# A change to a kernel

A Trainium2 kernel in raw Bass for eight cores. Each change is traced through the code before it is run; then its result is given, and at the end why.

## The inputs

From the reference program:

~~~python
kernel_name = 'mk_conv_preact_d2_conv_nchw2048_r2_bb03f7'
~~~

The reference program's inputs, by name, type and shape, before any split over the cores:

~~~text
x: float32 [4, 1024, 32, 32]
L0_conv_w_hw: float32 [32, 32, 1, 1]
L0_conv_b_hw: float32 [32]
L0_conv_gn_w: float32 [32]
L0_conv_gn_b: float32 [32]
L0_conv_w_b1: float32 [32, 32, 3, 3]
L0_conv_b_b1: float32 [32]
L0_conv_a_b1: float32 [1]
L0_conv_w_b2: float32 [32, 32, 3, 3]
L0_conv_b_b2: float32 [32]
L0_conv_a_b2: float32 [1]
L0_conv_w_cat: float32 [32, 64, 1, 1]
L0_conv_b_cat: float32 [32]
L1_conv_w_hw: float32 [32, 32, 1, 1]
L1_conv_b_hw: float32 [32]
L1_conv_gn_w: float32 [32]
L1_conv_gn_b: float32 [32]
L1_conv_w_b1: float32 [32, 32, 3, 3]
L1_conv_b_b1: float32 [32]
L1_conv_a_b1: float32 [1]
L1_conv_w_b2: float32 [32, 32, 3, 3]
L1_conv_b_b2: float32 [32]
L1_conv_a_b2: float32 [1]
L1_conv_w_cat: float32 [32, 64, 1, 1]
L1_conv_b_cat: float32 [32]
~~~

## The kernel

This version passes the check below. Parts that the changes do not touch are left out, as marked.

~~~python
from contextlib import ExitStack
import numpy as np
import concourse.bass as bass
from concourse import mybir
from concourse.alu_op_type import AluOpType as ALU
ACT = mybir.ActivationFunctionType
F32 = mybir.dt.float32
F16 = mybir.dt.float16
BF16 = mybir.dt.bfloat16
I32 = mybir.dt.int32
AX = mybir.AxisListType
CORES = 8
P = 128
B, CH, H, W = 4, 1024, 32, 32
CG = 32
G = P // CG
NPIX = H * W
TILES = B * CH // P // CORES
EPS = 1e-5
LAYERS = 2
LAST = LAYERS * TILES - 1
GX = 256
SHIFTS = (-1, 0, 1, 3)
PITCH = W + 2
LEAD = 2
SLOTS = H + 1
PADDED = LEAD + SLOTS * PITCH + 2
CONV_BASE = (0, -1)
CONV_DX = ((-1, 0, 1), (-2, 0, 2))
CONV_BLOCKS = ((0, 1, 2, None), (0, None, 1, 2))
HALF = NPIX // 2
HROWS = H // 2
VEC = ("b_hw", "gn_w", "gn_b", "b_b1", "b_b2", "b_cat", "a_b1", "a_b2")
NV = len(VEC)
C_CONV = NV
N_SMALL = C_CONV + 2 * 3 * CG
C_CATN = 0
C_CATT = 2 * P
N_CAT = 4 * P
REPS = 3
HLS = 3
class Inst:
    def __init__(self, n):
        self.n = n
    def __add__(self, d):
        return Inst(self.n + d)
    def __sub__(self, d):
        return Inst(self.n - d)
    @property
    def live(self):
        return 0 <= self.n <= LAST
    @property
    def layer(self):
        return self.n // TILES
    @property
    def parity(self):
        return self.n % 2
    @property
    def tile(self):
        return self.n % TILES
    @property
    def before(self):
        return Inst(self.n - TILES)
    @property
    def after(self):
        return Inst(self.n + TILES)
    def done(self, per=1):
        return (self.n + 1) * per
    @property
    def whole(self):
        return [(self.n + 1, slice(0, NPIX))]
    @property
    def parts(self):
        if self.n < LAST:
            return self.whole
        return [(self.n + 1 + i, slice(i * HALF, (i + 1) * HALF)) for i in range(2)]
def half(stage, i):
    def on_half(n):
        stage(n, n.parts[i:i + 1])
    return on_half
def run_steps(prologue, order, epilogue):
    ahead = set()
    for stage, n in prologue:
        stage(Inst(n))
        ahead.add((stage, n))
    for n in range(LAST):
        for stage, offset in order:
            if Inst(n + offset).live and (stage, n + offset) not in ahead:
                stage(Inst(n + offset))
    for stage, offset in epilogue:
        stage(Inst(LAST + offset))
def build(nc, x_in, par_in, hw_in, cat_in, out):
    with ExitStack() as ctx:
        def sb(name, shape, dt=F32):
            return ctx.enter_context(nc.sbuf_tensor(name, shape, dt))
        def psum(name, shape):
            return ctx.enter_context(nc.psum_tensor(name, shape, F32))
        sems = {}
        def sem(name):
            if name not in sems:
                sems[name] = ctx.enter_context(nc.semaphore(name))
            return sems[name]
# ... lines 103 to 112 left out
        def col(name, la, k=None):
            return single[name][:, la:la + 1] if k is None else pair[name][:, la, k:k + 1]
# ... lines 115 to 117 left out
        ones_blk = sb("ones_blk", [P, P])
        half_blk = sb("half_blk", [P, P])
        ones_all = sb("ones_all", [P, P])
# ... lines 121 to 124 left out
        v_blk = sb("v_blk", [P, LAYERS, P])
        v12_blk = sb("v12_blk", [P, LAYERS, P])
        v12_hi = sb("v12_hi", [P, LAYERS, P], F16)
# ... lines 128 to 139 left out
        rep = [sb(f"rep{i}", [P, G, 2, PADDED], F16) for i in range(REPS)]
# ... lines 141 to 148 left out
        thw = [sb(f"thw{i}", [P, 2 * H]) for i in range(4)]
# ... lines 150 to 154 left out
        SM = {}
        def sm(name, n, width=1):
            if name not in SM:
                SM[name] = (sum(w for _, w in SM.values()), width)
            at, w = SM[name]
            assert at + w <= 48
            return small[:, n.n % 4, at:at + w]
        keep = sb("keep", [P, TILES])
        mt = sb("mt", [P, TILES])
        zps = [psum(f"zps{k}", [P, NPIX]) for k in range(2)]
        wps = psum("wps", [P, NPIX])
        sps = psum("sps", [P, 512])
        hps = psum("hps", [P, 512])
        LARGEST, LARGEST_CAT, SHARES = slice(0, 2 * LAYERS), slice(4, 4 + LAYERS), slice(8, 8 + 2 * LAYERS)
        LOGIT, KAPPA, HW_OUT = slice(0, 1), slice(4, 5), slice(16, 16 + 2 * H)
        MEAN, VAR = slice(0, 1), slice(1, 2)
        def weights_bank(n):
            return zps[0] if n.n == LAST else wps
        def img(ap):
            return ap.rearrange("p (h w) -> p h w", w=W)
        def need(eng, name, n, per=1):
            if n.live:
                eng.wait_ge(sem(name), n.done(per))
        def need_sums(eng, n):
            if n.layer == 0:
                need(eng, "sx", n)
            else:
                need(eng, "xnew", n.before)
        COPIES = [(g, s) for s in range(len(SHIFTS)) for g in range(G)]
        FIRST_BLOCKS = G * (len(SHIFTS) - 1)
        ACT_SHARE = range(5, 9)
        POOL_SHARE = range(9, FIRST_BLOCKS)
        SP_SHARE = [i for i in range(len(COPIES)) if i not in ACT_SHARE and i not in POOL_SHARE]
        OTHER_COPIES = len(ACT_SHARE) + len(POOL_SHARE)
        def need_first_blocks(eng, n):
            i, uses = n.n % REPS, n.n // REPS + 1
            eng.wait_ge(sem(f"rep{i}"), 16 * (uses * FIRST_BLOCKS - (OTHER_COPIES if i == 0 else 0)))
            if n.n == 0:
                eng.wait_ge(sem("rep_act"), 16 * len(ACT_SHARE))
                eng.wait_ge(sem("rep_pool"), 16 * len(POOL_SHARE))
        def need_last_block(eng, n):
            eng.wait_ge(sem(f"rep_last{n.n % REPS}"), 16 * (n.n // REPS + 1) * G)
        def x_of(n):
            return xin[n.tile] if n.layer == 0 else xmid[n.tile]
        FIRST_HALVES = [(f"load0_{i}", slice(i * HALF, (i + 1) * HALF)) for i in range(2)]
        def need_x(eng, n):
            if n.layer == 0:
                for name in (s for s, _ in FIRST_HALVES) if n.n == 0 else (f"load{n.tile}",):
                    eng.wait_ge(sem(name), 16)
            else:
                need(eng, "xnew", n.before)
        def replicate(eng, n, copies, landed=None):
            need(eng, "l", n)
            need(eng, "z2", n - REPS)
            eng.wait_ge(sem("pads"), HLS + 2 * REPS)
            src, dst = hl[n.n % HLS], rep[n.n % REPS]
            for g, s in (COPIES[i] for i in copies):
                shift = SHIFTS[s]
                r0 = max(0, shift - 1)
                r1 = min(H, H + shift)
                at = LEAD + (r0 - shift + 1) * PITCH
                size = (r1 - r0) * PITCH
                eng.dma_start(
                    dst[s * CG:(s + 1) * CG, g, :, at:at + size],
                    src[g * CG:(g + 1) * CG, :, r0 * PITCH:r0 * PITCH + size],
                ).then_inc(sem(landed or (f"rep_last{n.n % REPS}" if s == len(SHIFTS) - 1 else f"rep{n.n % REPS}")), 16)
        block = ctx.enter_context(nc.Block())
        @block.sync
        def _(sp):
            for half_sem, at in FIRST_HALVES:
                sp.dma_start(xin[0][:, at], x_in[0][:, at]).then_inc(sem(half_sem), 16)
            sp.dma_start(par[:], par_in).then_inc(sem("par"), 16)
            def load(n):
                sp.dma_start(xin[n.tile][:], x_in[n.tile]).then_inc(sem(f"load{n.tile}"), 16)
            def load_matrices(n):
                sp.dma_start(w_hw[:], hw_in).then_inc(sem("w_hw"), 16)
                sp.dma_start(w_cat[:], cat_in).then_inc(sem("w_cat"), 16)
            def replicate_all(n):
                replicate(sp, n, SP_SHARE if n.n == 0 else range(len(COPIES)))
            def store(n):
                if n.layer == 1:
                    for i, (count, at) in enumerate(n.parts):
                        sp.wait_ge(sem("fin"), count - TILES)
                        sp.dma_start(out[n.tile][:, at], yout[n.tile][:, at]).then_inc(sem(f"store{n.tile}_{i}"), 16)
            run_steps([(load, 1), (load_matrices, 0), (replicate_all, 0), (load, 2), (replicate_all, 1), (load, 3)],
                      [(replicate_all, 2), (store, -2)],
                      [(store, -2), (store, -1), (store, 0)])
            for n in range(TILES, LAST + 1):
                for i, _ in enumerate(Inst(n).parts):
                    sp.wait_ge(sem(f"store{n % TILES}_{i}"), 16)
        @block.gpsimd
        def _(pool):
            g = nc.gpsimd
            chain = [0]
            def then(ins):
                chain[0] += 1
                ins.then_inc(sem("setup_pool"), 1)
                pool.wait_ge(sem("setup_pool"), chain[0])
            then(g.memset(ones_blk[:], 0.0))
            for i in range(G):
                at = slice(i * CG, (i + 1) * CG)
                g.memset(ones_blk[at, at], 1.0).then_inc(sem("blocks"), 1)
            pool.wait_ge(sem("blocks"), G)
            g.memset(ones_all[:], 1.0).then_inc(sem("ones_all"), 1)
            g.memset(nums[:, 0:1], -0.5)
            g.memset(nums[:, 1:2], 0.5)
# ... lines 261 to 268 left out
            for i in range(REPS):
                g.memset(rep[i][:, :, :, 0:head], 0.0).then_inc(sem("pads"), 1)
                g.memset(rep[i][:, :, :, tail:PADDED], 0.0).then_inc(sem("pads"), 1)
            def deviation(n):
                need(pool, "veps", n)
                g.tensor_tensor(sm("rs", n, 2), sm("veps", n, 2), nums[:, 0:2], ALU.pow).then_inc(sem("rs"), 1)
                need(pool, "rs", n)
                g.tensor_tensor(sm("nmr", n), sm("negm", n), sm("rs", n, 2)[:, 0:1], ALU.mult).then_inc(sem("nmr"), 1)
            def normalise(n):
                need(pool, "xnew", n - 4)
                need(pool, "wsum", n - 3)
                g.tensor_scalar(gx[n.n % 4][:], x_of(n)[:], sm("negm", n), sm("rs", n, 2)[:, 0:1],
                                ALU.add, ALU.mult).then_inc(sem("gx"), 1)
            def half_scale(n):
                g.tensor_tensor(sm("hr", n), sm("rs", n, 2)[:, 0:1], nums[:, 4:5], ALU.mult).then_inc(sem("hr"), 1)
            def low(n):
                need(pool, "gx", n)
                need(pool, "h", n)
                dst = hl[n.n % HLS][:, :, :].rearrange("p e (h w) -> p e h w", w=PITCH)
                g.tensor_tensor(dst[:, 1, :, 0:W], img(gx[n.n % 4][:]), dst[:, 0, :, 0:W],
                                ALU.subtract).then_inc(sem("l"), 1)
            def replicate_share(n):
                replicate(pool, n, POOL_SHARE, "rep_pool")
            def gate_columns(n):
                need(pool, "thw", n)
                g.tensor_scalar(colp1[n.n % 4][:], thw[n.n % 4][:, H:2 * H], 1.0, 1.0, ALU.add,
                                ALU.mult).then_inc(sem("colp1"), 1)
                need(pool, "colp1", n)
                need(pool, "gate", n - 2)
                need(pool, "gx", n)
                need(pool, "pre_c", n - 2)
                cols = colp1[n.n % 4][:].unsqueeze(1).broadcast_to([P, H, W])
                g.tensor_tensor(img(gate1[n.parity][:]), img(gx[n.n % 4][:]), cols, ALU.mult).then_inc(sem("gate1"), 1)
            def gate_mean(n):
                need(pool, "gate", n)
                g.tensor_tensor(sm("negmu", n), sm("gsum", n), nums[:, 2:3], ALU.mult).then_inc(sem("negmu"), 1)
            def gate_rstd(n):
                need(pool, "sqg", n)
                g.tensor_tensor(sm("vg", n), sm("gsq", n), nums[:, 3:4], ALU.add).then_inc(sem("vg"), 1)
                need(pool, "vg", n)
                g.tensor_tensor(sm("rg", n), sm("vg", n), nums[:, 0:1], ALU.pow).then_inc(sem("rg"), 1)
                need(pool, "rg", n)
                if n.n == 0:
                    pool.wait_ge(sem("bases"), 1)
                g.tensor_tensor(sm("rwv", n), sm("rg", n), col("gn_w_v", n.layer), ALU.mult).then_inc(sem("rwv"), 1)
                g.tensor_tensor(sm("rw", n), sm("rg", n), col("gn_w_n", n.layer), ALU.mult).then_inc(sem("rw"), 1)
                need(pool, "rw", n)
                need(pool, "negmu", n)
                g.tensor_scalar(sm("shift", n), sm("rw", n), sm("negmu", n), vec["gn_b"][n.layer],
                                ALU.mult, ALU.add).then_inc(sem("shift"), 1)
            def totals(n):
                g.tensor_scalar(sm("cx", n), sm("negm", n), float(NPIX), sm("sx", n),
                                ALU.mult, ALU.add).then_inc(sem("cx"), 1)
                need(pool, "cx", n)
                g.tensor_tensor(sm("gsumx", n), sm("cx", n), sm("rs", n, 2)[:, 0:1], ALU.mult).then_inc(sem("gsumx"), 1)
                if n.layer == 0:
                    g.tensor_scalar(keep[:, n.tile:n.tile + 1], sm("negm", n), -2.0 * GX, 0.0,
                                    ALU.mult, ALU.add).then_inc(sem("keep"), 1)
                else:
                    slot = slice(n.tile, n.tile + 1)
                    pool.wait_ge(sem("keep"), n.tile + 1)
                    g.tensor_scalar(mt[:, slot], keep[:, slot], sm("negm", n), 0.5 / GX,
                                    ALU.subtract, ALU.mult).then_inc(sem("mty"), 1)
                g.tensor_scalar(sm("q", n), sm("rs", n, 2)[:, 1:2], 2.0 * GX if n.layer == 0 else 1.0, 1.0,
                                ALU.mult, ALU.add).then_inc(sem("q"), 1)
                need(pool, "gsumx", n)
                if n.n == 0:
                    pool.wait_ge(sem("weights"), 1)
                scales = pair["scale"][:, n.layer]
                g.tensor_tensor(sm("gs", n, 2), scales, sm("gsumx", n).broadcast_to([P, 2]), ALU.mult).then_inc(sem("gs"), 1)
            run_steps([(deviation, 0), (normalise, 0), (half_scale, 0), (replicate_share, 0),
                       (deviation, 1), (normalise, 1), (half_scale, 1), (totals, 0), (gate_columns, 0)],
                      [(gate_mean, 0), (gate_columns, 1), (gate_rstd, 0), (deviation, 2), (half_scale, 2),
                       (totals, 1), (normalise, 2), (low, 2)],
                      [(gate_mean, 0), (gate_rstd, 0)])
        @block.scalar
        def _(act):
            a = nc.scalar
            act.wait_ge(sem("blocks"), G)
            group_mean = 1.0 / (CG * NPIX)
            for blk, value in ((mean_blk, group_mean), (var_blk, group_mean / GX ** 2), (half_blk, 0.5)):
                a.activation(blk[:], ones_blk[:], ACT.Identity, scale=value).then_inc(sem("scaled_blocks"), 1)
            def softmax_gn_b(n):
                act.wait_ge(sem("negbmax"), 1)
                for la in range(LAYERS):
                    a.activation(col("e11", la), vec["gn_b"][la], ACT.Exp, bias=col("negbmax", la)).then_inc(sem("e11"), 1)
                    a.activation(gnb_e[:, la], gnb_all[:, la], ACT.Exp, bias=col("negbmax", la),
                                 accum_out=col("e11sum", la)).then_inc(sem("e11"), 1)
            def replicate_share(n):
                replicate(act, n, ACT_SHARE, "rep_act")
            def scale_cat(n):
                act.wait_ge(sem("w_cat"), 16)
                act.wait_ge(sem("weights"), 1)
                for la in range(LAYERS):
                    for k in range(2):
                        at = C_CATT + k * P
                        a.activation(cat_t[:, la, k], w_cat[:, la, at:at + P], ACT.Identity,
                                     scale=col("unscale", la, k)).then_inc(sem("cat_t"), 1)
            def scale_blocks(n):
                act.wait_ge(sem("bases"), 1)
                for la in range(LAYERS):
                    a.activation(v12_blk[:, la], ones_blk[:], ACT.Identity, scale=col("v12", la)).then_inc(sem("v12_blk"), 1)
                    a.activation(v12_hi[:, la], ones_blk[:], ACT.Identity, scale=col("v12", la)).then_inc(sem("v12_blk"), 1)
                for la in range(LAYERS):
                    a.activation(v_blk[:, la], ones_blk[:], ACT.Identity, scale=col("v_base", la)).then_inc(sem("v_blk"), 1)
            def square_x(n):
                need_x(act, n)
                need(act, "sqx", n - 1)
                if n.n < 2:
                    a.activation(junk[0][:], x_of(n)[:], ACT.Square, bias=x_of(n)[:, 0:1], scale=-1.0,
                                 accum_out=sm("xsq", n)).then_inc(sem("sqx"), 1)
                    return
                need(act, "negm", n)
                a.activation(junk[0][:], x_of(n)[:], ACT.Square, bias=sm("negm", n),
                             accum_out=sm("ssq", n)).then_inc(sem("sqx"), 1)
            def high(n):
                need(act, "nmr", n)
                if (n - HLS).live:
# ... lines 387 to 390 left out
                a.activation(dst[:, 0, :, 0:W], img(x_of(n)[:]), ACT.Identity, bias=sm("nmr", n),
                             scale=sm("rs", n, 2)[:, 0:1]).then_inc(sem("h"), 1)
            def gates(n):
                need(act, "hw", n)
                need(act, "hr", n)
                if n.n == 0:
                    act.wait_ge(sem("scaled_vec"), 1)
                a.activation(thw[n.n % 4][:], sps[:, HW_OUT], ACT.Tanh, bias=col("half_b_hw", n.layer),
                             scale=sm("hr", n)).then_inc(sem("thw"), 1)
            def square_gate(n):
                need(act, "negmu", n)
                need(act, "sqg", n - 1)
                a.activation(junk[1][:], gate[n.parity][:], ACT.Square, bias=sm("negmu", n),
                             accum_out=sm("gsq", n)).then_inc(sem("sqg"), 1)
            def slope_conv(n, k, parts):
                need(act, f"pre{k + 1}", n - 1)
                la = n.layer
                for count, at in parts:
                    act.wait_ge(sem(f"z{k + 1}"), count)
                    a.activation(slope[k][:, at], zps[k][:, at], ACT.Identity, bias=col("slope_b", la, k),
                                 scale=vec[f"a_b{k + 1}"][la]).then_inc(sem(f"slope{k + 1}"), 1)
            def slope1(n):
                slope_conv(n, 0, n.whole)
            def slope2(n, parts=None):
                slope_conv(n, 1, parts or n.parts)
            def exponent(n):
                need(act, "negmax", n)
                a.activation(sm("e", n), lrep[n.n % 4][:, 0:1], ACT.Exp, bias=sm("negmax", n)).then_inc(sem("exp"), 1)
                a.activation(eall[n.n % 4][:], lall[n.n % 4][:], ACT.Exp, bias=sm("negmax", n),
                             accum_out=sm("esum", n)).then_inc(sem("esum"), 1)
            def tanh_weights(n, parts=None):
                need(act, "kap", n)
                for count, at in parts or n.parts:
                    act.wait_ge(sem("w"), count)
                    w = weights_bank(n)[:, at]
                    a.activation(w, w, ACT.Tanh, bias=sm("kap", n),
                                 scale=col("half_tanh", n.layer)).then_inc(sem("tanhw"), 1)
            def final(n, parts=None):
                if n.layer == 1:
                    act.wait_ge(sem("mty"), n.tile + 1)
                    y = yout[n.tile]
                    for count, at in parts or n.parts:
                        act.wait_ge(sem("xnew"), count)
                        a.activation(y[:, at], y[:, at], ACT.Identity, bias=mt[:, n.tile:n.tile + 1], scale=0.5 / GX).then_inc(sem("fin"), 1)
            run_steps([(square_x, 0), (high, 0), (square_x, 1), (replicate_share, 0), (high, 1), (softmax_gn_b, 0),
                       (scale_cat, 0), (gates, 0), (slope1, 0), (square_x, 2), (gates, 1), (square_gate, 0),
                       (scale_blocks, 0)],
                      [(slope2, -1), (square_gate, 0), (gates, 1), (square_x, 2), (exponent, -1),
                       (slope1, 0), (high, 2), (tanh_weights, -1), (final, -1)],
                      [(slope2, -1), (square_gate, 0), (exponent, -1), (slope1, 0), (tanh_weights, -1),
                       (half(slope2, 0), 0), (half(slope2, 1), 0), (final, -1),
                       (exponent, 0), (half(tanh_weights, 0), 0),
                       (half(tanh_weights, 1), 0), (half(final, 0), 0), (half(final, 1), 0)])
        @block.vector
        def _(dve):
            v = nc.vector
            chain = [0]
            def then(ins):
                chain[0] += 1
                ins.then_inc(sem("setup_dve"), 1)
                dve.wait_ge(sem("setup_dve"), chain[0])
# ... lines 452 to 454 left out
            def vec_of(name):
                return par[:, :, VEC.index(name)]
            def largest_conv(la):
                def stage(n):
                    dve.wait_ge(sem("par"), 16)
                    for k in range(2):
                        at = C_CONV + k * 3 * CG
                        v.tensor_reduce(wmax[:, 2 * la + k:2 * la + k + 1], par[:, la, at:at + 3 * CG], AX.X, ALU.max,
                                        apply_absolute_value=True).then_inc(sem("wmax"), 1)
                return stage
            def largest_cat(n):
                dve.wait_ge(sem("w_cat"), 16)
                for la in range(LAYERS):
                    v.tensor_reduce(wmax[:, 2 * LAYERS + la:2 * LAYERS + la + 1], w_cat[:, la, C_CATN:C_CATN + 2 * P], AX.X,
                                    ALU.max, apply_absolute_value=True).then_inc(sem("wmax_cat"), 1)
            def setup_vectors(n):
                then(v.tensor_copy(gnb_rep[:], vec_of("gn_b").unsqueeze(2).broadcast_to([P, LAYERS, CG])))
                for la in range(LAYERS):
                    ins = v.transpose(gnb_all[:, la], gnb_rep[:, la])
                then(ins)
                v.tensor_reduce(single["negbmax"][:], gnb_all[:], AX.X, ALU.max, negate=True).then_inc(sem("negbmax"), 1)
                v.tensor_scalar(single["half_b_hw"][:], vec_of("b_hw"), 0.5, None, ALU.mult).then_inc(sem("scaled_vec"), 1)
                then(v.tensor_scalar(single["gn_w_n"][:], vec_of("gn_w"), float(NPIX) ** 0.5, None, ALU.mult))
            def power_of_two(bound, largest):
                then(v.tensor_scalar(bound, largest, 2.0 ** -20, None, ALU.max))
                then(v.tensor_scalar(bound.bitcast(I32), bound.bitcast(I32), 0x7F800000, None, ALU.bitwise_and))
            def setup_scales(n):
                dve.wait_ge(sem("largest"), 1)
                power_of_two(p2[:, 0:2 * LAYERS], wps[:, LARGEST])
                p2_conv = p2[:, 0:2 * LAYERS].rearrange("p (l k) -> p l k", k=2)
                v.tensor_scalar(unscale, p2_conv, 2.0 ** -14 / GX, None, ALU.mult)
                then(v.reciprocal(scale, p2_conv))
                then(v.tensor_scalar(scale, scale, 2.0 ** 14, None, ALU.mult))
                v.scalar_tensor_tensor(bias, b_conv, float(GX), scale, ALU.mult, ALU.mult)
            def setup_weights(n):
                for la in range(LAYERS):
                    for k in range(2):
                        at = C_CONV + k * 3 * CG
                        ins = v.tensor_scalar(wscaled[:, la, k, :], par[:, la, at:at + 3 * CG], col("scale", la, k), None,
                                              ALU.mult)
# ... lines 495 to 499 left out
                v.tensor_tensor(lo, whole, hi, ALU.subtract).then_inc(sem("weights"), 1)
            def setup_shares(n):
                dve.wait_ge(sem("e11"), 2 * LAYERS)
                then(v.reciprocal(single["x11"][:], single["e11sum"][:]))
                v.tensor_tensor(single["x11"][:], single["x11"][:], single["e11"][:], ALU.mult).then_inc(sem("x11"), 1)
                dve.wait_ge(sem("x11"), 1)
                v.tensor_tensor(single["k0"][:], single["x11"][:], vec_of("b_cat"), ALU.mult)
# ... lines 507 to 511 left out
                dve.wait_ge(sem("v12"), 1)
# ... lines 513 to 521 left out
                v.tensor_tensor(single["v12"][:], whole_v, per_share, ALU.mult)
# ... lines 523 to 529 left out
                v.scalar_tensor_tensor(base, vs_base, float(GX), per_share, ALU.mult, ALU.mult).then_inc(sem("bases"), 1)
            def setup_low_blocks(n):
                dve.wait_ge(sem("bases"), 1)
                dve.wait_ge(sem("v12_blk"), 2 * LAYERS)
                v.tensor_tensor(v12_lo[:], v12_blk[:], v12_hi[:], ALU.subtract).then_inc(sem("consts"), 1)
# ... lines 535 to 546 left out
            def column_sums(n):
                v.tensor_reduce(xs[n.n % 4][:, H:2 * H], x_of(n)[:].rearrange("p (h w) -> p w h", w=W), AX.X,
                                ALU.add).then_inc(sem("xs"), 1)
            def gate_input(n):
                need(dve, "negm", n)
                need(dve, "rows", n)
                need(dve, "xs", n)
                need(dve, "hw", n - 4)
                v.tensor_scalar(hwin[n.n % 4][:], xs[n.n % 4][:], 1.0 / W, sm("negm", n),
                                ALU.mult, ALU.add).then_inc(sem("hwin"), 1)
            def pivot(n):
                need_sums(dve, n)
                first = x_of(n)[:, 0:1]
                v.tensor_scalar(sm("twice", n), first, 2.0, None, ALU.mult).then_inc(sem("twice"), 1)
                v.tensor_scalar(sm("around", n), first, -float(NPIX), sm("sx", n), ALU.mult,
                                ALU.add).then_inc(sem("around"), 1)
            def mean(n):
                need(dve, "m", n)
                need(dve, "gs", n - 4)
                need(dve, "q", n - 4)
                v.tensor_scalar(sm("negm", n), hps[:, MEAN], -1.0, None, ALU.mult).then_inc(sem("negm"), 1)
# ... lines 568 to 580 left out
            def variance(n):
                need(dve, "var", n)
                eps = EPS / GX ** 2 if n.layer == 0 else 4 * EPS
                v.tensor_scalar(sm("veps", n, 2), hps[:, VAR].broadcast_to([P, 2]), eps, None,
                                ALU.add).then_inc(sem("veps"), 1)
            def low(n):
                need(dve, "gx", n)
                need(dve, "h", n)
                dst = hl[n.n % HLS][:, :, :].rearrange("p e (h w) -> p e h w", w=PITCH)
                v.tensor_tensor(dst[:, 1, :, 0:W], img(gx[n.n % 4][:]), dst[:, 0, :, 0:W],
                                ALU.subtract).then_inc(sem("l"), 1)
# ... lines 592 to 599 left out
            def prelu1(n):
                prelu(n, 0, n.whole)
            def prelu2(n, parts=None):
                prelu(n, 1, parts or n.parts)
            def branch_sums(n):
                need(dve, "gs", n)
                need(dve, "pre1", n)
                need(dve, "pre2", n)
                for k in range(2):
                    v.tensor_scalar(sm("y", n, 2)[:, k:k + 1], sm("psum", n, 3)[:, k:k + 1], sm("gs", n, 2)[:, k:k + 1],
                                    None, ALU.add).then_inc(sem("y"), 1)
            def gate_rows(n):
                need(dve, "gate1", n)
                need(dve, "wsum", n - 2)
                need(dve, "sqg", n - 2)
                rows = thw[n.n % 4][:, 0:H].unsqueeze(2).broadcast_to([P, H, W])
                v.scalar_tensor_tensor(img(gate[n.parity][:]), rows, 1.0, img(gate1[n.parity][:]), ALU.add, ALU.mult,
                                       accum_out=sm("gsum", n)).then_inc(sem("gate"), 1)
            def logits(n):
                need(dve, "mx2", n)
                v.tensor_scalar(lrep[n.n % 4][:], sps[:, LOGIT].broadcast_to([P, CG]), 1.0 / NPIX,
                                vec["b_cat"][n.layer], ALU.mult, ALU.add).then_inc(sem("logits"), 1)
                need(dve, "logits", n)
                v.transpose(lall[n.n % 4][:], lrep[n.n % 4][:]).then_inc(sem("lall"), 1)
                need(dve, "lall", n)
                v.tensor_reduce(sm("negmax", n), lall[n.n % 4][:], AX.X, ALU.max, negate=True).then_inc(sem("negmax"), 1)
            def softmax(n):
                need(dve, "esum", n)
                v.reciprocal(sm("rsum", n), sm("esum", n)).then_inc(sem("rsum"), 1)
                need(dve, "rsum", n)
                need(dve, "rwv", n)
                v.tensor_scalar(sm("u", n), sm("rsum", n), sm("rwv", n), sm("e", n), ALU.mult,
                                ALU.mult).then_inc(sem("u"), 1)
            def constant_terms(n):
                need(dve, "rsum", n)
                v.tensor_scalar(sm("x21", n), sm("e", n), sm("rsum", n), None, ALU.mult).then_inc(sem("x21"), 1)
                need(dve, "shift", n)
                need(dve, "x21", n)
                v.tensor_scalar(sm("c", n), sm("x21", n), sm("shift", n), col("k0", n.layer),
                                ALU.mult, ALU.add).then_inc(sem("c"), 1)
            def gate_weights(n):
                need(dve, "u", n)
                v.tensor_scalar(u_blk[:], v_blk[:, n.layer], sm("u", n), None, ALU.mult).then_inc(sem("u_blk"), 1)
            def sum_second(n, parts=None):
                need(dve, "pre1", n)
                for count, at in parts or n.parts:
                    dve.wait_ge(sem("pre2"), count)
                    v.scalar_tensor_tensor(pre[1][:, at], pre[1][:, at], col("ratio", n.layer, 1), pre[0][:, at], ALU.mult,
                                           ALU.add).then_inc(sem("pre_c"), 1)
            def sum_gate(n):
                need(dve, "u", n)
                need(dve, "pre_c", n)
                need(dve, "gate", n)
                need(dve, "w", n - 1)
                v.scalar_tensor_tensor(wsum[:], gate[n.parity][:], sm("u", n), pre[1][:], ALU.mult,
                                       ALU.add).then_inc(sem("wsum"), 1)
            def kappa(n):
                need(dve, "kappa", n)
                v.tensor_copy(sm("kap", n), sps[:, KAPPA]).then_inc(sem("kap"), 1)
            def update(n, parts=None):
                need(dve, "q", n)
                if n.layer == 0:
# ... lines 662 to 665 left out
                for count, at in parts or n.parts:
                    dve.wait_ge(sem("tanhw"), count)
                    v.scalar_tensor_tensor(yout[n.tile][:, at], weights_bank(n)[:, at], sm("q", n), gx[n.n % 4][:, at], ALU.add,
                                           ALU.mult).then_inc(sem("xnew"), 1)
            run_steps([(row_sums, 0), (pivot, 0), (moments, 0), (largest_conv(0), 0), (variance, 0), (largest_conv(1), 0),
                       (row_sums, 1), (pivot, 1), (low, 0), (moments, 1), (setup_scales, 0), (variance, 1),
                       (setup_weights, 0), (low, 1), (setup_vectors, 0), (column_sums, 0), (gate_input, 0),
                       (row_sums, 2), (largest_cat, 0), (setup_shares, 0), (column_sums, 1), (gate_input, 1), (mean, 2),
                       (gate_rows, 0), (prelu1, 0), (setup_bases, 0), (variance, 2), (column_sums, 2), (gate_input, 2),
                       (setup_low_blocks, 0), (row_sums, 3)],
                      [(gate_rows, 0), (prelu2, -1), (branch_sums, -1), (mean, 2), (sum_second, -1), (logits, -1),
                       (row_sums, 2), (variance, 2), (softmax, -1), (sum_gate, -1), (constant_terms, -1), (prelu1, 0),
                       (kappa, -1), (column_sums, 2), (gate_input, 2), (update, -1)],
                      [(gate_rows, 0), (prelu2, -1), (branch_sums, -1), (sum_second, -1), (logits, -1),
                       (softmax, -1), (sum_gate, -1), (constant_terms, -1), (prelu1, 0), (kappa, -1), (update, -1),
                       (half(prelu2, 0), 0), (branch_sums, 0), (half(prelu2, 1), 0), (half(sum_second, 0), 0),
                       (logits, 0), (half(sum_second, 1), 0), (softmax, 0), (gate_weights, 0),
                       (constant_terms, 0), (kappa, 0), (half(update, 0), 0), (half(update, 1), 0)])
        @block.tensor
        def _(pe):
            t = nc.tensor
            def warm_up(times):
                def stage(n):
                    pe.wait_ge(sem("ones_all"), 1)
                    for _ in range(times):
                        t.matmul(zps[1][:, 0:P], ones_all[:], ones_all[:], start=True, stop=True)
                return stage
            def setup_largest(n):
                pe.wait_ge(sem("ones_all"), 1)
                pe.wait_ge(sem("wmax"), 2 * LAYERS)
                t.matmul(wps[:, LARGEST], ones_all[:], wmax[:, 0:2 * LAYERS], start=True, stop=True).then_inc(sem("largest"), 1)
            def setup_shares(n):
                pe.wait_ge(sem("weights"), 1)
                pe.wait_ge(sem("wmax_cat"), LAYERS)
                t.matmul(wps[:, LARGEST_CAT], ones_all[:], wmax[:, 2 * LAYERS:3 * LAYERS], start=True, stop=True)
                pe.wait_ge(sem("x11"), 1)
                for la in range(LAYERS):
                    for k in range(2):
                        at, to = C_CATN + k * P, SHARES.start + 2 * la + k
                        ins = t.matmul(wps[:, to:to + 1], w_cat[:, la, at:at + P], col("x11", la), start=True, stop=True)
                ins.then_inc(sem("v12"), 1)
            def conv_part(n, k, half, d):
                la = n.layer
                if half == 0 and d == 0:
# ... lines 710 to 713 left out
                    if n.n == 0:
                        pe.wait_ge(sem("weights"), 1)
                    need(pe, f"pre{k + 1}", n - 1)
                row0 = CONV_BASE[k] + 1 + half * HROWS
# ... lines 718 to 729 left out
            PARTS = [(k, half, d) for k in range(2) for half in range(2) for d in range(3)]
            def conv(first, last):
                def stage(n):
                    for part in PARTS[first:last]:
                        conv_part(n, *part)
                return stage
            def mean_x2(n):
                need(pe, "y", n, 2)
                need(pe, "kap", n - 1)
                need(pe, "thw", n + 2 if (n + 2).live else n + 1 if (n + 1).live else n)
                if n.n == 0:
                    pe.wait_ge(sem("cat_t"), 2 * LAYERS)
                for k in range(2):
                    ins = t.matmul(sps[:, LOGIT], cat_t[:, n.layer, k], sm("y", n, 2)[:, k:k + 1], start=(k == 0),
                                   stop=(k == 1 and n.n < LAST))
                if n.n == LAST:
                    pe.wait_ge(sem("pre2"), LAST + 2)
                    ins = t.matmul(sps[:, LOGIT], cat_t[:, n.layer, 1], sm("psum", n, 3)[:, 2:3], start=False, stop=True)
                ins.then_inc(sem("mx2"), 1)
            def mean_x(n):
                need_sums(pe, n)
                if n.n == 0:
                    pe.wait_ge(sem("scaled_blocks"), 2)
                need(pe, "veps", n - 1)
                t.matmul(hps[:, MEAN], mean_blk[:], sm("sx", n), start=True, stop=True).then_inc(sem("m"), 1)
            def var_x(n):
                need(pe, "ssq" if n.n < 2 else "sqx", n)
                t.matmul(hps[:, VAR], var_blk[:], sm("ssq", n), start=True, stop=True).then_inc(sem("var"), 1)
            def hw_gates(n):
                need(pe, "hwin", n)
                need(pe, "thw", n - 1)
                need(pe, "kap", n - 3)
                if n.n == 0:
                    pe.wait_ge(sem("w_hw"), 16)
                t.matmul(sps[:, HW_OUT], w_hw[:, n.layer], hwin[n.n % 4][:],
                         start=True, stop=True).then_inc(sem("hw"), 1)
            def constants(n):
                if n.n == 0:
                    pe.wait_ge(sem("scaled_blocks"), 3)
                need(pe, "c", n)
                need(pe, "logits", n)
                t.matmul(sps[:, KAPPA], half_blk[:], sm("c", n), start=True, stop=True).then_inc(sem("kappa"), 1)
            def weights_gx(n):
                if n.n == 0:
                    pe.wait_ge(sem("consts"), 1)
                need(pe, "pre1" if n.n == LAST else "xnew", n if n.n == LAST else n - 1)
                passes = ((0, v12_hi), (0, v12_lo), (1, v12_hi))
                for half in range(2):
                    at = slice(half * HALF, (half + 1) * HALF)
                    for p, (part, w) in enumerate(passes):
                        rows = hl[n.n % HLS][:, part].rearrange("p (h w) -> p h w", w=PITCH)
                        ins = t.matmul(weights_bank(n)[:, at], w[:, n.layer],
                                       rows[:, half * HROWS:(half + 1) * HROWS, 0:W], start=(p == 0), stop=False)
                ins.then_inc(sem("wgx"), 1)
            def weights(n):
                if n.n == 0:
                    pe.wait_ge(sem("v_blk"), LAYERS)
                need(pe, "wsum", n)
                for half in range(2):
                    at = slice(half * HALF, (half + 1) * HALF)
                    ins = t.matmul(wps[:, at], v_blk[:, n.layer], wsum[:, at], start=False, stop=True)
                ins.then_inc(sem("w"), 1)
            def last_convs(n, parts=None):
                for count, at in parts or n.parts:
                    pe.wait_ge(sem("pre_c"), count)
                    t.matmul(weights_bank(n)[:, at], v_blk[:, n.layer], pre[1][:, at], start=False, stop=False)
            def last_weights(n, parts=None):
                pe.wait_ge(sem("u_blk"), 1)
                for _, at in parts or n.parts:
                    t.matmul(weights_bank(n)[:, at], u_blk[:], gate[n.parity][:, at], start=False, stop=True).then_inc(sem("w"), 1)
            first, second, third, fourth, fifth = conv(0, 2), conv(2, 4), conv(4, 6), conv(6, 8), conv(8, 12)
            run_steps([(mean_x, 0), (var_x, 0), (setup_largest, 0), (mean_x, 1), (warm_up(8), 0), (var_x, 1),
                       (warm_up(24), 1), (first, 0), (second, 0), (hw_gates, 0), (third, 0), (fourth, 0), (mean_x, 2),
                       (fifth, 0), (hw_gates, 1), (setup_shares, 0), (var_x, 2)],
                      [(first, 0), (mean_x, 2), (hw_gates, 1), (second, 0), (mean_x2, -1), (third, 0),
                       (var_x, 2), (weights_gx, -1), (fourth, 0), (constants, -1), (weights, -1),
                       (fifth, 0)],
                      [(conv(0, 4), 0), (mean_x2, -1), (conv(4, 6), 0), (weights_gx, -1), (constants, -1),
                       (weights, -1), (conv(6, 12), 0), (weights_gx, 0),
                       (mean_x2, 0), (half(last_convs, 0), 0), (half(last_convs, 1), 0),
                       (half(last_weights, 0), 0), (constants, 0), (half(last_weights, 1), 0)])
def pack(w_hw, b_hw, gn_w, gn_b, w_b1, b_b1, a_b1, w_b2, b_b2, a_b2, w_cat, b_cat):
    small, hw, cat = (np.zeros((P, size), np.float32) for size in (N_SMALL, P, N_CAT))
    for i, a in enumerate((b_hw, gn_w, gn_b, b_b1, b_b2, b_cat)):
        small[:, i] = np.tile(a, G)
# ... lines 815 to 823 left out
        def put(into, at, m):
            into[rows, at + g * CG:at + (g + 1) * CG] = m
# ... lines 826 to 831 left out
NAMES = ("w_hw", "b_hw", "gn_w", "gn_b", "w_b1", "b_b1", "a_b1", "w_b2", "b_b2", "a_b2", "w_cat", "b_cat")
def kernel(**inputs):
# ... lines 834 to 839 left out
    x_in = nc.dram_tensor("x_in", x.shape[1:], F32, kind="ExternalInput").ap()
    given = [nc.dram_tensor(name, a.shape, F32, kind="ExternalInput").ap() for name, a in params.items()]
    out = nc.dram_tensor("out", x.shape[1:], F32, kind="ExternalOutput").ap()
# ... lines 843 to 847 left out
~~~

## The check

Each version is built for the chip and then run in the instruction-level simulator with its race detector on. The run must end, and the outputs must be finite and agree with the reference within bounds. A version can fail by a data race, a semaphore race, a deadlock, NaN or inf, wrong values, a read of memory that it has not written, or a refusal by the build. The simulator fills memory that was never written with NaN and refuses most reads of bytes that still belong to an earlier tile.

## Change 1, to the kernel above

~~~diff
--- before.py
+++ after.py
@@ -182,16 +182,8 @@
                 need(eng, "xnew", n.before)
         COPIES = [(g, s) for s in range(len(SHIFTS)) for g in range(G)]
         FIRST_BLOCKS = G * (len(SHIFTS) - 1)
-        ACT_SHARE = range(5, 9)
-        POOL_SHARE = range(9, FIRST_BLOCKS)
-        SP_SHARE = [i for i in range(len(COPIES)) if i not in ACT_SHARE and i not in POOL_SHARE]
-        OTHER_COPIES = len(ACT_SHARE) + len(POOL_SHARE)
         def need_first_blocks(eng, n):
-            i, uses = n.n % REPS, n.n // REPS + 1
-            eng.wait_ge(sem(f"rep{i}"), 16 * (uses * FIRST_BLOCKS - (OTHER_COPIES if i == 0 else 0)))
-            if n.n == 0:
-                eng.wait_ge(sem("rep_act"), 16 * len(ACT_SHARE))
-                eng.wait_ge(sem("rep_pool"), 16 * len(POOL_SHARE))
+            eng.wait_ge(sem(f"rep{n.n % REPS}"), 16 * (n.n // REPS + 1) * FIRST_BLOCKS)
         def need_last_block(eng, n):
             eng.wait_ge(sem(f"rep_last{n.n % REPS}"), 16 * (n.n // REPS + 1) * G)
         def x_of(n):
@@ -203,12 +195,12 @@
                     eng.wait_ge(sem(name), 16)
             else:
                 need(eng, "xnew", n.before)
-        def replicate(eng, n, copies, landed=None):
+        def replicate(eng, n):
             need(eng, "l", n)
             need(eng, "z2", n - REPS)
             eng.wait_ge(sem("pads"), HLS + 2 * REPS)
             src, dst = hl[n.n % HLS], rep[n.n % REPS]
-            for g, s in (COPIES[i] for i in copies):
+            for g, s in COPIES:
                 shift = SHIFTS[s]
                 r0 = max(0, shift - 1)
                 r1 = min(H, H + shift)
@@ -217,7 +209,7 @@
                 eng.dma_start(
                     dst[s * CG:(s + 1) * CG, g, :, at:at + size],
                     src[g * CG:(g + 1) * CG, :, r0 * PITCH:r0 * PITCH + size],
-                ).then_inc(sem(landed or (f"rep_last{n.n % REPS}" if s == len(SHIFTS) - 1 else f"rep{n.n % REPS}")), 16)
+                ).then_inc(sem(f"rep_last{n.n % REPS}" if s == len(SHIFTS) - 1 else f"rep{n.n % REPS}"), 16)
         block = ctx.enter_context(nc.Block())
         @block.sync
         def _(sp):
@@ -226,17 +218,18 @@
             sp.dma_start(par[:], par_in).then_inc(sem("par"), 16)
             def load(n):
                 sp.dma_start(xin[n.tile][:], x_in[n.tile]).then_inc(sem(f"load{n.tile}"), 16)
-            def load_matrices(n):
+            def load_hw(n):
                 sp.dma_start(w_hw[:], hw_in).then_inc(sem("w_hw"), 16)
+            def load_cat(n):
                 sp.dma_start(w_cat[:], cat_in).then_inc(sem("w_cat"), 16)
             def replicate_all(n):
-                replicate(sp, n, SP_SHARE if n.n == 0 else range(len(COPIES)))
+                replicate(sp, n)
             def store(n):
                 if n.layer == 1:
                     for i, (count, at) in enumerate(n.parts):
                         sp.wait_ge(sem("fin"), count - TILES)
                         sp.dma_start(out[n.tile][:, at], yout[n.tile][:, at]).then_inc(sem(f"store{n.tile}_{i}"), 16)
-            run_steps([(load, 1), (load_matrices, 0), (replicate_all, 0), (load, 2), (replicate_all, 1), (load, 3)],
+            run_steps([(load, 1), (load_hw, 0), (load, 2), (load_cat, 0), (load, 3), (replicate_all, 0), (replicate_all, 1)],
                       [(replicate_all, 2), (store, -2)],
                       [(store, -2), (store, -1), (store, 0)])
             for n in range(TILES, LAST + 1):
@@ -287,8 +280,13 @@
                 dst = hl[n.n % HLS][:, :, :].rearrange("p e (h w) -> p e h w", w=PITCH)
                 g.tensor_tensor(dst[:, 1, :, 0:W], img(gx[n.n % 4][:]), dst[:, 0, :, 0:W],
                                 ALU.subtract).then_inc(sem("l"), 1)
-            def replicate_share(n):
-                replicate(pool, n, POOL_SHARE, "rep_pool")
+            def scale_blocks(n):
+                pool.wait_ge(sem("bases"), 1)
+                for la in range(LAYERS):
+                    g.tensor_scalar(v12_blk[:, la], ones_blk[:], col("v12", la), 0.0, ALU.mult, ALU.add).then_inc(sem("v12_blk"), 1)
+                    g.tensor_scalar(v12_hi[:, la], ones_blk[:], col("v12", la), 0.0, ALU.mult, ALU.add).then_inc(sem("v12_blk"), 1)
+                for la in range(LAYERS):
+                    g.tensor_scalar(v_blk[:, la], ones_blk[:], col("v_base", la), 0.0, ALU.mult, ALU.add).then_inc(sem("v_blk"), 1)
             def gate_columns(n):
                 need(pool, "thw", n)
                 g.tensor_scalar(colp1[n.n % 4][:], thw[n.n % 4][:, H:2 * H], 1.0, 1.0, ALU.add,
@@ -336,8 +334,9 @@
                     pool.wait_ge(sem("weights"), 1)
                 scales = pair["scale"][:, n.layer]
                 g.tensor_tensor(sm("gs", n, 2), scales, sm("gsumx", n).broadcast_to([P, 2]), ALU.mult).then_inc(sem("gs"), 1)
-            run_steps([(deviation, 0), (normalise, 0), (half_scale, 0), (replicate_share, 0),
-                       (deviation, 1), (normalise, 1), (half_scale, 1), (totals, 0), (gate_columns, 0)],
+            run_steps([(deviation, 0), (normalise, 0), (half_scale, 0), (deviation, 1), (normalise, 1), (low, 1),
+                       (half_scale, 1), (totals, 0), (gate_columns, 0), (scale_blocks, 0), (gate_mean, 0), (gate_rstd, 0),
+                       (deviation, 2), (half_scale, 2), (normalise, 2), (low, 2), (totals, 1), (gate_columns, 1)],
                       [(gate_mean, 0), (gate_columns, 1), (gate_rstd, 0), (deviation, 2), (half_scale, 2),
                        (totals, 1), (normalise, 2), (low, 2)],
                       [(gate_mean, 0), (gate_rstd, 0)])
@@ -354,8 +353,6 @@
                     a.activation(col("e11", la), vec["gn_b"][la], ACT.Exp, bias=col("negbmax", la)).then_inc(sem("e11"), 1)
                     a.activation(gnb_e[:, la], gnb_all[:, la], ACT.Exp, bias=col("negbmax", la),
                                  accum_out=col("e11sum", la)).then_inc(sem("e11"), 1)
-            def replicate_share(n):
-                replicate(act, n, ACT_SHARE, "rep_act")
             def scale_cat(n):
                 act.wait_ge(sem("w_cat"), 16)
                 act.wait_ge(sem("weights"), 1)
@@ -364,13 +361,6 @@
                         at = C_CATT + k * P
                         a.activation(cat_t[:, la, k], w_cat[:, la, at:at + P], ACT.Identity,
                                      scale=col("unscale", la, k)).then_inc(sem("cat_t"), 1)
-            def scale_blocks(n):
-                act.wait_ge(sem("bases"), 1)
-                for la in range(LAYERS):
-                    a.activation(v12_blk[:, la], ones_blk[:], ACT.Identity, scale=col("v12", la)).then_inc(sem("v12_blk"), 1)
-                    a.activation(v12_hi[:, la], ones_blk[:], ACT.Identity, scale=col("v12", la)).then_inc(sem("v12_blk"), 1)
-                for la in range(LAYERS):
-                    a.activation(v_blk[:, la], ones_blk[:], ACT.Identity, scale=col("v_base", la)).then_inc(sem("v_blk"), 1)
             def square_x(n):
                 need_x(act, n)
                 need(act, "sqx", n - 1)
@@ -432,9 +422,9 @@
                     for count, at in parts or n.parts:
                         act.wait_ge(sem("xnew"), count)
                         a.activation(y[:, at], y[:, at], ACT.Identity, bias=mt[:, n.tile:n.tile + 1], scale=0.5 / GX).then_inc(sem("fin"), 1)
-            run_steps([(square_x, 0), (high, 0), (square_x, 1), (replicate_share, 0), (high, 1), (softmax_gn_b, 0),
-                       (scale_cat, 0), (gates, 0), (slope1, 0), (square_x, 2), (gates, 1), (square_gate, 0),
-                       (scale_blocks, 0)],
+            run_steps([(square_x, 0), (high, 0), (square_x, 1), (high, 1), (softmax_gn_b, 0), (scale_cat, 0), (gates, 0),
+                       (slope1, 0), (square_x, 2), (square_gate, 0), (slope2, 0), (high, 2), (exponent, 0), (gates, 1),
+                       (square_x, 3), (slope1, 1), (tanh_weights, 0)],
                       [(slope2, -1), (square_gate, 0), (gates, 1), (square_x, 2), (exponent, -1),
                        (slope1, 0), (high, 2), (tanh_weights, -1), (final, -1)],
                       [(slope2, -1), (square_gate, 0), (exponent, -1), (slope1, 0), (tanh_weights, -1),
@@ -669,10 +659,12 @@
                                            ALU.mult).then_inc(sem("xnew"), 1)
             run_steps([(row_sums, 0), (pivot, 0), (moments, 0), (largest_conv(0), 0), (variance, 0), (largest_conv(1), 0),
                        (row_sums, 1), (pivot, 1), (low, 0), (moments, 1), (setup_scales, 0), (variance, 1),
-                       (setup_weights, 0), (low, 1), (setup_vectors, 0), (column_sums, 0), (gate_input, 0),
-                       (row_sums, 2), (largest_cat, 0), (setup_shares, 0), (column_sums, 1), (gate_input, 1), (mean, 2),
-                       (gate_rows, 0), (prelu1, 0), (setup_bases, 0), (variance, 2), (column_sums, 2), (gate_input, 2),
-                       (setup_low_blocks, 0), (row_sums, 3)],
+                       (setup_weights, 0), (setup_vectors, 0), (largest_cat, 0), (setup_shares, 0),
+                       (column_sums, 0), (gate_input, 0), (row_sums, 2), (setup_bases, 0), (mean, 2), (prelu1, 0),
+                       (gate_rows, 0), (setup_low_blocks, 0), (column_sums, 1), (gate_input, 1), (variance, 2),
+                       (prelu2, 0), (branch_sums, 0), (sum_second, 0), (logits, 0), (row_sums, 3), (softmax, 0),
+                       (sum_gate, 0), (constant_terms, 0), (mean, 3), (column_sums, 2), (gate_input, 2), (prelu1, 1),
+                       (kappa, 0)],
                       [(gate_rows, 0), (prelu2, -1), (branch_sums, -1), (mean, 2), (sum_second, -1), (logits, -1),
                        (row_sums, 2), (variance, 2), (softmax, -1), (sum_gate, -1), (constant_terms, -1), (prelu1, 0),
                        (kappa, -1), (column_sums, 2), (gate_input, 2), (update, -1)],
@@ -684,11 +676,11 @@
         @block.tensor
         def _(pe):
             t = nc.tensor
-            def warm_up(times):
+            def warm_up(bank, times):
                 def stage(n):
                     pe.wait_ge(sem("ones_all"), 1)
                     for _ in range(times):
-                        t.matmul(zps[1][:, 0:P], ones_all[:], ones_all[:], start=True, stop=True)
+                        t.matmul(bank[:, HALF:HALF + P], ones_all[:], ones_all[:], start=True, stop=True)
                 return stage
             def setup_largest(n):
                 pe.wait_ge(sem("ones_all"), 1)
@@ -798,9 +790,12 @@
                 for _, at in parts or n.parts:
                     t.matmul(weights_bank(n)[:, at], u_blk[:], gate[n.parity][:, at], start=False, stop=True).then_inc(sem("w"), 1)
             first, second, third, fourth, fifth = conv(0, 2), conv(2, 4), conv(4, 6), conv(6, 8), conv(8, 12)
-            run_steps([(mean_x, 0), (var_x, 0), (setup_largest, 0), (mean_x, 1), (warm_up(8), 0), (var_x, 1),
-                       (warm_up(24), 1), (first, 0), (second, 0), (hw_gates, 0), (third, 0), (fourth, 0), (mean_x, 2),
-                       (fifth, 0), (hw_gates, 1), (setup_shares, 0), (var_x, 2)],
+            run_steps([(mean_x, 0), (var_x, 0), (setup_largest, 0), (mean_x, 1), (warm_up(zps[1], 8), 0), (var_x, 1),
+                       (warm_up(zps[1], 20), 0), (setup_shares, 0), (warm_up(zps[1], 10), 0), (first, 0), (second, 0),
+                       (hw_gates, 0), (third, 0), (mean_x, 2), (fourth, 0), (fifth, 0), (var_x, 2),
+                       (warm_up(wps, 20), 0), (mean_x2, 0), (weights_gx, 0), (first, 1), (second, 1), (mean_x, 3),
+                       (hw_gates, 1), (third, 1), (constants, 0), (weights, 0), (fourth, 1), (hw_gates, 2), (var_x, 3),
+                       (fifth, 1)],
                       [(first, 0), (mean_x, 2), (hw_gates, 1), (second, 0), (mean_x2, -1), (third, 0),
                        (var_x, 2), (weights_gx, -1), (fourth, 0), (constants, -1), (weights, -1),
                        (fifth, 0)],
~~~

### Trace

1. The diff hunk by hunk.
- Copy shares: the constants ACT_SHARE, POOL_SHARE, SP_SHARE and OTHER_COPIES go. `need_first_blocks` now waits only on `rep{i}`.
- `replicate`: it walks all 16 COPIES and increments only `rep{i}` or `rep_last{i}`.
- SP: `load_matrices` splits into `load_hw` and `load_cat`, and all loads come before `replicate_all(0)`.
- Pool: `replicate_share` goes. `scale_blocks` arrives, writing v12_blk, v12_hi and v_blk and incrementing `v12_blk` and `v_blk`. The prologue grows to (gate_columns, 1) and gains `low(1)`.
- ACT: `replicate_share` and `scale_blocks` go. The prologue grows to tanh_weights(0).
- DVE: `low(1)` goes, and instance 0's prelu2 through kappa move into the prologue.
- PE: `warm_up` takes a bank and writes columns HALF:HALF+P. The prologue gains mean_x2(0), weights_gx(0), the convolutions of instance 1, constants(0), weights(0) and hw_gates(2).

2. Constants: TILES = 4·1024/128/8 = 4, LAST = 7. COPIES has 16 entries, FIRST_BLOCKS = 12, G = 4. For n = 0, `rep0` must reach 16·1·12 = 192. SP now issues the 12 copies with s = 0..2, each adding 16, so it reaches 192. For n = 3, slot 0, the wait is 384 and 24 copies have gone there. `rep_last0` gets 4 copies per use, so 64 and 128. The counts agree. The removed `rep_act` and `rep_pool` waits leave no increment behind. Both waits require the full total of the copies issued up to that use, and `need(eng, "z2", n - REPS)` holds back the slot's next use, so no partial sum satisfies them.

3. SP order: do the loads ahead of `replicate_all(0)` block anything? `load` and the matrix loads wait on nothing. `replicate` then waits for `l` ≥ 1 and `pads` ≥ 3 + 6 = 9. The `pads` producers are partly left out; the pool setup runs before its prologue and is unchanged. SP can proceed.

4. Semaphore `l` now has another early producer: DVE `low(0)`, then pool `low(1)`. Could pool's increment satisfy `l` ≥ 1 first? Pool `low(1)` waits for `gx` ≥ 2 and `h` ≥ 2. Normalise(1) follows deviation(1), which waits for `veps` ≥ 2, and `veps` is incremented by DVE `variance(1)`. In the DVE prologue `(low, 0)` stands before `(variance, 1)`. The Trainium skill states that VectorE is a strict FIFO, so low(0) comes first. After that every `low` from 1 on is on pool, except where the printed order gives DVE none. The order of increments is therefore 0, 1, 2.

5. Pool `scale_blocks`: all operands are SBUF, which pool may access, with [P, 1] scalars, and v12_hi is an F16 output. It waits for `bases` ≥ 1. DVE `setup_bases` raises `bases` last and waits for `v12` (PE setup_shares). `setup_low_blocks` then waits for `v12_blk` ≥ 2·LAYERS = 4, matching two increments for each of two layers. PE waits for `v_blk` ≥ 2, also matched. ones_blk was written on pool, and `blocks` was waited for there before the prologue, so each core's bytes are complete.

6. Warm-up: `bank[:, HALF:HALF + P]` is columns 512..639, the second 2 KiB bank. For zps[1] the later convolution on PE overwrites it in program order. For wps, LARGEST, LARGEST_CAT and SHARES lie in columns 0..11, the first bank, which is the one DVE reads. The second bank has no reader then, so no bank conflict arises.

7. PE prologue, waits in order. `setup_shares` needs `weights`, `wmax_cat` ≥ 2 and `x11`. DVE has setup_weights, largest_cat and setup_shares with only `e11` ≥ 4 between, which ACT gives in softmax_gn_b after high(1). High(1) needs `nmr` ≥ 2, from pool's deviation(1), which waits for `veps` ≥ 2 from variance(1), earlier on DVE. That closes. Then first(0), second(0), hw_gates(0) need `rep0` and `hwin` ≥ 1; gate_input(0) precedes setup_bases on DVE. mean_x(2) needs `sx` ≥ 3, from row_sums(2), and `veps` ≥ 2. var_x(2) needs `sqx` ≥ 3: ACT square_x(2) needs `negm` ≥ 3 from DVE mean(2), which needs `m` ≥ 3, already issued on PE. ACT reaches it past gates(0) (`hw` ≥ 1) and slope1(0) (`z1`). All of these can be met as far as the printed lines show (conv_part, prelu and setup_bases are partly left out).

8. Next on PE, behind `(warm_up(wps, 20), 0)`, is `(mean_x2, 0)`. Its body has `need(pe, "y", n, 2)`, `need(pe, "kap", n - 1)` and `need(pe, "thw", n + 2 if (n + 2).live else ...)`. For n = 0, Inst(2) is live, and `done` is 3, so PE waits for `thw` ≥ 3. The kap wait is skipped, as Inst(-1) is not live. Who increments `thw`? Only ACT `gates`, one per instance. Gates(n) begins with `need(act, "hw", n)`, so gates(1) needs `hw` ≥ 2 and gates(2) needs `hw` ≥ 3.

9. `hw` is incremented only by PE `hw_gates`. In the new prologue, before (mean_x2, 0), there is just (hw_gates, 0), giving `hw` = 1. (hw_gates, 1) stands after (mean_x, 3), and (hw_gates, 2) after (fourth, 1), both behind mean_x2(0). So `thw` can reach 1, not 3. Does the diff touch the wait inside mean_x2? No PE hunk covers that body; the only PE hunks are warm_up and the prologue list.

10. Comparison with the old order: mean_x2(0) ran in loop trip n = 1, as `(mean_x2, -1)`, after `(hw_gates, 1)` of that trip, which is hw_gates(2). By then `hw` = 3 had been issued and the wait could be met. The move broke that relation.

11. The ACT side offers no other escape: after square_x(2) its prologue holds square_gate(0), slope2(0), high(2), exponent(0), gates(1). Exponent(0) waits for `negmax` ≥ 1, from DVE logits(0), which waits for `mx2` ≥ 1, raised at the end of mean_x2(0). So ACT also stops before gates(1), and gates(2) is only in the loop. DVE stops in logits(0). This is a second link of the same cycle: even gates(1) lies behind mean_x2(0).

12. The forecast: every engine up to mean_x2(0) has satisfiable waits, and no unordered access turned up earlier. PE then waits for `thw` ≥ 3 with the needed hw_gates behind it in its own queue, on every schedule. The wait can never be met, so a deadlock is expected as the first failure. Any reported race in the shared `l` counter is less likely, because step 4 orders it.

Verdict before the run: it deadlocks (chance of passing: 2 in 100).

### Result

The version deadlocked.

~~~text
DeadlockException: Deadlock detected!
simulate(): machine quiescent with 15 timeline(s) still parked — deadlock:
  Core 0: ACT waits for DVE, DVE waits for PE, PE waits for ACT.
  Core 0: ACT is stuck at I-588 (Activation, kernel.py:408): negmax (Sem167) is 0 and must be >= 1. DVE I-943 (TensorReduce, kernel.py:615) would add 1, but comes 2 instructions after I-939, where DVE is stuck; 7 more instructions would add to it.
  Core 0: DVE is stuck at I-939 (TensorScalarPtr, kernel.py:610): mx2 (Sem195) is 0 and must be >= 1. PE I-1594 (Matmult, kernel.py:735) would add 1, but comes 2 instructions after 
~~~

## Trying a fix

Steps 8 to 11 found it: `negmax` 0, `mx2` 0 and PE's unmet `thw` ≥ 3; the message is cut at PE. `mean_x2(0)` may require only `thw` ≥ 1. The reordered `sps` users then need `logits` before `hw_gates(1)`, `thw` ≥ 2 before `constants(0)`, `kap` before `hw_gates(2)`.

~~~diff
--- before.py
+++ after.py
@@ -729,5 +729,5 @@
                 need(pe, "y", n, 2)
                 need(pe, "kap", n - 1)
-                need(pe, "thw", n + 2 if (n + 2).live else n + 1 if (n + 1).live else n)
+                need(pe, "thw", n if n.n == 0 else n + 2 if (n + 2).live else n + 1 if (n + 1).live else n)
                 if n.n == 0:
                     pe.wait_ge(sem("cat_t"), 2 * LAYERS)
@@ -751,5 +751,7 @@
                 need(pe, "hwin", n)
                 need(pe, "thw", n - 1)
-                need(pe, "kap", n - 3)
+                need(pe, "kap", n - 2 if n.n == 2 else n - 3)
+                if n.n == 1:
+                    need(pe, "logits", n - 1)
                 if n.n == 0:
                     pe.wait_ge(sem("w_hw"), 16)
@@ -759,4 +761,5 @@
                 if n.n == 0:
                     pe.wait_ge(sem("scaled_blocks"), 3)
+                    need(pe, "thw", n + 1)
                 need(pe, "c", n)
                 need(pe, "logits", n)
~~~

Only `hw_gates(0)` precedes `mean_x2(0)`, so `thw` ≥ 1 covers ACT's read of the bank and opens the cycle. The added waits close: DVE reaches `logits(0)` without `hw_gates(1)`, ACT runs `gates(1)` without `constants(0)`, and `kappa(0)` follows `prelu1(1)`, fed by `third(1)`. From `mean_x2(1)` on, the old relations return. The remaining risk is a wait in a left-out line, likely in prelu or `row_sums`, or another race that the deadlock hid. Chance of passing: 76 in 100.

The patched version passed the check.

The run confirms that the three hunks together end the ring and that no further race shows; it tested none of them alone, and the patched version was not run on a chip. The patch cures the fault and keeps the new prologues. In exchange, in the prologue PE holds `hw_gates(1)`, `constants(0)` and `hw_gates(2)` for readers of `sps`.

## Why change 1 failed

The rule comes from the code: each queue runs in order, and here each of the three engines waits for a count that another of them raises only behind the point where it is stuck itself. A chip would hang too, since no count can arrive.

Before the change, `mean_x2(0)` ran in the trip n = 1, behind `hw_gates(2)`. The look-ahead wait could be met there, and it also kept PE's writes to the one bank of `sps` apart from ACT's read of HW_OUT.

The trace in hindsight. The forecast was right. Steps 8, 9 and 11 decided it.

Step 4 is right about the order, but its clause "except where the printed order gives DVE none" excepts nothing: DVE issues only `low(0)`, and pool issues `low(1)` onward.

Step 6 holds: columns 512 to 639 of fp32 lie in the second bank, and the printed setup readers use columns 0 to 11.

Step 7 is inexact in "with only `e11` ≥ 4 between": `largest_cat` also waits for `w_cat` ≥ 16, which the SP load supplies, so its conclusion stands.

Steps 2, 3, 5 and 7 leaned on left-out parts of conv_part, prelu, setup_bases and pool's setup. The failing run got through the setup as far as `mean_x2(0)`, and the patched version passed with those lines as they are.

To carry over. When a stage moves from a loop into a prologue, recompute each of its look-ahead waits, such as `n + 2`, against the increments issued before its new place, and list which shared PSUM bank accesses that wait had been ordering.
